# Pass 2 rework: the half-word flip moved from Vector to GpSimd, and convolution statistics aggregated in batches of four pairs

A Trainium2 kernel in raw Bass, reviewed for correctness before it was run.

## The reference

~~~python
import numpy as np
import jax
import jax.numpy as jnp
def _softmax(x, axis=-1):
    return jax.nn.softmax(x, axis=axis)
def _gelu(x):
    return jax.nn.gelu(x, approximate=True)
def _silu(x):
    return jax.nn.silu(x)
def _sigmoid(x):
    return jax.nn.sigmoid(x)
def _layernorm(x, axis=-1, eps=1e-5):
    m = jnp.mean(x, axis=axis, keepdims=True)
    v = jnp.var(x, axis=axis, keepdims=True)
    return (x - m) / jnp.sqrt(v + eps)
def _scatter_add(tgt, idx, src, axis=0):
    return tgt.at[idx].add(src)
def _segment_sum(src, seg, n):
    return jax.ops.segment_sum(src, seg, n)
kernel_name = 'mk_conv_preact_d2_conv_nchw512_25efb1'
def setup_inputs(seed: int = 0):
    np.random.seed(seed)
    _w = jnp.asarray
    def _rec_inputs():
        import jax
        import jax.numpy as jnp
        _gk = jax.random.key(seed)
        x = -0.0001546 + 1 * jax.random.normal(jax.random.fold_in(_gk, 1), (2048, 512, 8, 8), jnp.float32)
        return x
    x = _rec_inputs()
    def _L0_conv_setup():
        import jax, jax.numpy as jnp
        import numpy as np
        _TERMS = [(0, 0, 0, 1), (0, 1, 1, 1), (0, 2, 2, 1), (0, 3, 3, 1), (0, 4, 4, -1), (0, 5, 5, -1), (0, 6, 6, -1), (0, 7, 7, -1), (1, 0, 1, 1), (1, 1, 0, 1), (1, 2, 4, -1), (1, 3, 5, 1), (1, 4, 2, 1), (1, 5, 3, -1), (1, 6, 7, -1), (1, 7, 6, -1), (2, 0, 2, 1), (2, 1, 4, 1), (2, 2, 0, 1), (2, 3, 6, -1), (2, 4, 1, -1), (2, 5, 7, 1), (2, 6, 3, 1), (2, 7, 5, -1), (3, 0, 3, 1), (3, 1, 5, -1), (3, 2, 6, 1), (3, 3, 0, 1), (3, 4, 7, -1), (3, 5, 1, -1), (3, 6, 2, -1), (3, 7, 4, 1), (4, 0, 4, 1), (4, 1, 2, 1), (4, 2, 1, -1), (4, 3, 7, 1), (4, 4, 0, 1), (4, 5, 6, -1), (4, 6, 5, 1), (4, 7, 3, -1), (5, 0, 5, 1), (5, 1, 3, -1), (5, 2, 7, 1), (5, 3, 1, 1), (5, 4, 6, 1), (5, 5, 0, 1), (5, 6, 4, -1), (5, 7, 2, -1), (6, 0, 6, 1), (6, 1, 7, -1), (6, 2, 3, -1), (6, 3, 2, 1), (6, 4, 5, -1), (6, 5, 4, 1), (6, 6, 0, 1), (6, 7, 1, 1), (7, 0, 7, 1), (7, 1, 6, 1), (7, 2, 5, -1), (7, 3, 4, 1), (7, 4, 3, 1), (7, 5, 2, -1), (7, 6, 1, 1), (7, 7, 0, 1)]
        def _clifford_table():
            T = np.zeros((8, 8, 8), dtype=np.float32)
            for k, p, q, s in _TERMS:
                T[k, p, q] = s
            return jnp.asarray(T)
        _T = _clifford_table()
        key = jax.random.key(seed)
        k1, k2 = jax.random.split(key)
        C_in, C_out = (8, 8)
        x = jax.random.normal(k1, (4096, 512, C_in, 8), dtype=jnp.float32)
        weight = jax.random.normal(k2, (C_out, C_in, 8), dtype=jnp.float32) * C_in ** (-0.5)
        bias = jnp.zeros((C_out, 8), dtype=jnp.float32)
        return {'x': x, 'weight': weight, 'bias': bias}
    _L0_conv_all = _L0_conv_setup()
    _L0_conv_in = {k: v for k, v in _L0_conv_all.items() if k in ('weight', 'bias', )}
    del _L0_conv_all
    def _L1_conv_setup():
        import jax, jax.numpy as jnp
        import numpy as np
        from jax import lax
        EPS = 1e-05
        GROUPS = 16
        def _batchnorm(x, gamma, beta):
            m = jnp.mean(x, axis=(0, 2, 3), keepdims=True)
            v = jnp.mean((x - m) ** 2, axis=(0, 2, 3), keepdims=True)
            xhat = (x - m) * lax.rsqrt(v + EPS)
            return xhat * gamma[None, :, None, None] + beta[None, :, None, None]
        @jax.custom_vjp
        def binary_act(x):
            return jnp.sign(x)
        def _ba_fwd(x):
            return (jnp.sign(x), x)
        def _ba_bwd(x, g):
            return (jnp.clip(2.0 - 2.0 * jnp.abs(x), a_min=0.0) * g,)
        binary_act.defvjp(_ba_fwd, _ba_bwd)
        @jax.custom_vjp
        def binary_weight(w):
            return jnp.sign(w)
        def _bw_fwd(w):
            return (jnp.sign(w), w)
        def _bw_bwd(w, g):
            mask = jnp.logical_or(w >= 1.0, w <= -1.0)
            return (jnp.where(mask, 0.0, g),)
        binary_weight.defvjp(_bw_fwd, _bw_bwd)
        def _weight_scale(w):
            co = w.shape[0]
            wf = w.reshape(co, -1)
            bw = wf - jnp.mean(wf, axis=-1, keepdims=True)
            std = jnp.std(wf - jnp.mean(wf, axis=-1, keepdims=True), axis=-1, ddof=1, keepdims=True)
            bw = bw / std
            sw = jnp.mean(jnp.abs(bw), axis=-1).reshape(co, 1, 1, 1)
            return lax.stop_gradient(sw)
        key = jax.random.key(seed)
        ks = jax.random.split(key, 7)
        N, C, H, W = (64, 512, 32, 32)
        k = 3
        x = jax.random.normal(ks[0], (N, C, H, W), dtype=jnp.float32)
        conv_w = jax.random.normal(ks[1], (C, C // GROUPS, k, k), dtype=jnp.float32) * 0.1
        bn1_gamma = jnp.ones((C,), jnp.float32)
        bn1_beta = jnp.zeros((C,), jnp.float32)
        bn2_gamma = jnp.ones((C,), jnp.float32)
        bn2_beta = jnp.zeros((C,), jnp.float32)
        prelu_a = jnp.full((C,), 0.25, jnp.float32)
        return {'x': x, 'conv_w': conv_w, 'bn1_gamma': bn1_gamma, 'bn1_beta': bn1_beta, 'bn2_gamma': bn2_gamma, 'bn2_beta': bn2_beta, 'prelu_a': prelu_a}
    _L1_conv_all = _L1_conv_setup()
    _L1_conv_in = {k: v for k, v in _L1_conv_all.items() if k in ('conv_w', 'bn1_gamma', 'bn1_beta', 'bn2_gamma', 'bn2_beta', 'prelu_a', )}
    del _L1_conv_all
    return {
        "x": x,
        "L0_conv_weight": _L0_conv_in["weight"],
        "L0_conv_bias": _L0_conv_in["bias"],
        "L1_conv_conv_w": _L1_conv_in["conv_w"],
        "L1_conv_bn1_gamma": _L1_conv_in["bn1_gamma"],
        "L1_conv_bn1_beta": _L1_conv_in["bn1_beta"],
        "L1_conv_bn2_gamma": _L1_conv_in["bn2_gamma"],
        "L1_conv_bn2_beta": _L1_conv_in["bn2_beta"],
        "L1_conv_prelu_a": _L1_conv_in["prelu_a"],
    }
def reference(x, L0_conv_weight, L0_conv_bias, L1_conv_conv_w, L1_conv_bn1_gamma, L1_conv_bn1_beta, L1_conv_bn2_gamma, L1_conv_bn2_beta, L1_conv_prelu_a):
    import jax
    import jax.numpy as jnp
    def _L0_conv_ref(x, weight, bias):
        import jax, jax.numpy as jnp
        import numpy as np
        _TERMS = [(0, 0, 0, 1), (0, 1, 1, 1), (0, 2, 2, 1), (0, 3, 3, 1), (0, 4, 4, -1), (0, 5, 5, -1), (0, 6, 6, -1), (0, 7, 7, -1), (1, 0, 1, 1), (1, 1, 0, 1), (1, 2, 4, -1), (1, 3, 5, 1), (1, 4, 2, 1), (1, 5, 3, -1), (1, 6, 7, -1), (1, 7, 6, -1), (2, 0, 2, 1), (2, 1, 4, 1), (2, 2, 0, 1), (2, 3, 6, -1), (2, 4, 1, -1), (2, 5, 7, 1), (2, 6, 3, 1), (2, 7, 5, -1), (3, 0, 3, 1), (3, 1, 5, -1), (3, 2, 6, 1), (3, 3, 0, 1), (3, 4, 7, -1), (3, 5, 1, -1), (3, 6, 2, -1), (3, 7, 4, 1), (4, 0, 4, 1), (4, 1, 2, 1), (4, 2, 1, -1), (4, 3, 7, 1), (4, 4, 0, 1), (4, 5, 6, -1), (4, 6, 5, 1), (4, 7, 3, -1), (5, 0, 5, 1), (5, 1, 3, -1), (5, 2, 7, 1), (5, 3, 1, 1), (5, 4, 6, 1), (5, 5, 0, 1), (5, 6, 4, -1), (5, 7, 2, -1), (6, 0, 6, 1), (6, 1, 7, -1), (6, 2, 3, -1), (6, 3, 2, 1), (6, 4, 5, -1), (6, 5, 4, 1), (6, 6, 0, 1), (6, 7, 1, 1), (7, 0, 7, 1), (7, 1, 6, 1), (7, 2, 5, -1), (7, 3, 4, 1), (7, 4, 3, 1), (7, 5, 2, -1), (7, 6, 1, 1), (7, 7, 0, 1)]
        def _clifford_table():
            T = np.zeros((8, 8, 8), dtype=np.float32)
            for k, p, q, s in _TERMS:
                T[k, p, q] = s
            return jnp.asarray(T)
        _T = _clifford_table()
        wT = jnp.einsum('kpq,oip->oikq', _T.astype(weight.dtype), weight)
        out = jnp.einsum('oikq,biq->bok', wT, x.reshape(-1, *x.shape[-2:]))
        out = out.reshape(*x.shape[:-2], *out.shape[-2:])
        return out + bias
    def _L1_conv_ref(x, conv_w, bn1_gamma, bn1_beta, bn2_gamma, bn2_beta, prelu_a):
        import jax, jax.numpy as jnp
        import numpy as np
        from jax import lax
        EPS = 1e-05
        GROUPS = 16
        def _batchnorm(x, gamma, beta):
            m = jnp.mean(x, axis=(0, 2, 3), keepdims=True)
            v = jnp.mean((x - m) ** 2, axis=(0, 2, 3), keepdims=True)
            xhat = (x - m) * lax.rsqrt(v + EPS)
            return xhat * gamma[None, :, None, None] + beta[None, :, None, None]
        @jax.custom_vjp
        def binary_act(x):
            return jnp.sign(x)
        def _ba_fwd(x):
            return (jnp.sign(x), x)
        def _ba_bwd(x, g):
            return (jnp.clip(2.0 - 2.0 * jnp.abs(x), a_min=0.0) * g,)
        binary_act.defvjp(_ba_fwd, _ba_bwd)
        @jax.custom_vjp
        def binary_weight(w):
            return jnp.sign(w)
        def _bw_fwd(w):
            return (jnp.sign(w), w)
        def _bw_bwd(w, g):
            mask = jnp.logical_or(w >= 1.0, w <= -1.0)
            return (jnp.where(mask, 0.0, g),)
        binary_weight.defvjp(_bw_fwd, _bw_bwd)
        def _weight_scale(w):
            co = w.shape[0]
            wf = w.reshape(co, -1)
            bw = wf - jnp.mean(wf, axis=-1, keepdims=True)
            std = jnp.std(wf - jnp.mean(wf, axis=-1, keepdims=True), axis=-1, ddof=1, keepdims=True)
            bw = bw / std
            sw = jnp.mean(jnp.abs(bw), axis=-1).reshape(co, 1, 1, 1)
            return lax.stop_gradient(sw)
        res = x
        h = _batchnorm(x, bn1_gamma, bn1_beta)
        h = binary_act(h)
        sw = _weight_scale(conv_w)
        bw = binary_weight(conv_w) * sw
        h = lax.conv_general_dilated(h, bw, window_strides=(1, 1), padding=((1, 1), (1, 1)), feature_group_count=GROUPS, dimension_numbers=('NCHW', 'OIHW', 'NCHW'))
        h = _batchnorm(h, bn2_gamma, bn2_beta)
        h = h + res
        a = prelu_a[None, :, None, None]
        return jnp.where(h > 0, h, a * h)
    def _gn(v, G=32, eps=1e-5):
        B_, C_, H_, W_ = v.shape
        g = v.reshape(B_, G, C_ // G, H_, W_)
        m = jnp.mean(g, axis=(2, 3, 4), keepdims=True)
        s = jnp.var(g, axis=(2, 3, 4), keepdims=True)
        return ((g - m) / jnp.sqrt(s + eps)).reshape(v.shape)
    def _ln_c(v, eps=1e-6):
        m = jnp.mean(v, axis=1, keepdims=True)
        s = jnp.var(v, axis=1, keepdims=True)
        return (v - m) / jnp.sqrt(s + eps)
    def _ln_t(v, eps=1e-5):
        m = jnp.mean(v, axis=-1, keepdims=True)
        s = jnp.var(v, axis=-1, keepdims=True)
        return (v - m) / jnp.sqrt(s + eps)
    def _to_tokens(v):
        B_, C_, H_, W_ = v.shape
        return v.reshape(B_, C_, H_ * W_).transpose(0, 2, 1)
    def _from_tokens(t, like):
        B_, C_, H_, W_ = like.shape
        return t.transpose(0, 2, 1).reshape(B_, C_, H_, W_)
    x = x + _L0_conv_ref(_gn(x), L0_conv_weight, L0_conv_bias)
    x = x + _L1_conv_ref(_gn(x), L1_conv_conv_w, L1_conv_bn1_gamma, L1_conv_bn1_beta, L1_conv_bn2_gamma, L1_conv_bn2_beta, L1_conv_prelu_a)
    return x
_drawn_inputs = setup_inputs
def setup_inputs(seed=0):
    import zlib
    import numpy as np
    out = dict(_drawn_inputs(seed))
    spreads = {'L0_conv_bias': (0.0, 0.1),
     'L1_conv_bn1_gamma': (1.0, 0.598),
     'L1_conv_bn1_beta': (0.0, 0.1),
     'L1_conv_bn2_gamma': (1.0, 0.2),
     'L1_conv_bn2_beta': (0.0, 0.407),
     'L1_conv_prelu_a': (0.25, 0.6)}
    factors = {}
    for name, (base, spread) in spreads.items():
        noise = np.random.default_rng([zlib.crc32(name.encode()), seed]).standard_normal(out[name].shape)
        drawn = base * np.exp(spread * noise) if base else spread * noise
        out[name] = jnp.asarray(drawn.astype(out[name].dtype))
    for name, factor in factors.items():
        out[name] = (out[name] * factor).astype(out[name].dtype)
    return out
~~~

## The kernel before

This version passed the check below.

Parts that the change does not touch are left out, as marked.

~~~python
from contextlib import ExitStack
import numpy as np
import concourse.bass as bass
from concourse import mybir
ALU = mybir.AluOpType
ACT = mybir.ActivationFunctionType
F32 = mybir.dt.float32
F16 = mybir.dt.float16
BF16 = mybir.dt.bfloat16
I32 = mybir.dt.int32
I16 = mybir.dt.int16
P = 128
C = 512
S = 64
SIDE = 8
J = C // P
NQ = 4
GC = 16
GROUPS = C // GC
SL = GC * S
FU = NQ * SL
UNIT = NQ * (P // GROUPS)
BANK = 512
PAIRS = GC // 2
HEAD = TAIL = 4
SLOTS = 4
EPS = 1e-5
ST = 6
TAPS = 9
CG = 32
IMG = 16
PACK = 1024.0
WORD = 64.0
HALF16 = 32768
ROOT = 32.0
ON_DVE = 7
RANKS = 6 * 2 * NQ
SIGNS = ['++++----', '+++--+--', '+-+++--+', '+--++-+-', '+-+-++-+', '++---+++', '+++-+-+-', '++-++-++']
def clifford_terms():
    bits = [0, 1, 2, 4, 3, 5, 6, 7]
    table = np.zeros((8, 8, 8), np.float32)
    for k in range(8):
        for q in range(8):
            table[k, bits.index(bits[k] ^ bits[q]), q] = 1.0 if SIGNS[k][q] == "+" else -1.0
    return table
def two_layer_kernel(nc, x, w0, b0, conv_w, g1, be1, g2, be2, prelu_a, ident_in, quarter_in, clif_in, pick_in, out):
    N = x.shape[0]
    B = N // UNIT
    T2 = (B // 2) * J
    T3 = B
    assert B * UNIT == N and B % 4 == 0 and B > HEAD + TAIL
    xb = x.rearrange("(u n m) (g c) h w -> u (m g) n (c h w)", n=NQ, m=4, g=GROUPS)
    ob = out.rearrange("(u n m) (g c) h w -> u (m g) n (c h w)", n=NQ, m=4, g=GROUPS)
    y_dram = nc.dram_tensor("y_scratch", [B, P * FU], F32).ap()
    h_dram = nc.dram_tensor("h_scratch", [B // 2, P * FU], I32).ap()
    bn1_dram = nc.dram_tensor("bn1_scratch", [C, 2], F32).ap()
    bn2_dram = nc.dram_tensor("bn2_scratch", [C, 2], F32).ap()
    y_unit = y_dram.rearrange("b (p f) -> b p f", p=P)
    y_half = y_dram.rearrange("b (p a f) -> b a p f", p=P, a=2)
    y_chan = y_dram.rearrange("b (m k c f) -> b k c m f", m=4, k=J, c=P)
    h_chan = h_dram.rearrange("b (m k c f) -> b k c m f", m=4, k=J, c=P)
    h_half = h_dram.rearrange("b (p a f) -> b a p f", p=P, a=2)
    with ExitStack() as ctx:
        def sb(name, shape, dt=F32):
            return ctx.enter_context(nc.sbuf_tensor(name, shape, dt))
        def sem(name):
            return ctx.enter_context(nc.semaphore(name))
        ring_x = sb("ring_x", [P, SLOTS, FU])
        ring_z = sb("ring_z", [P, 2, FU])
        ring_y = sb("ring_y", [P, 2, FU])
        ring_g = sb("ring_g", [P, SLOTS, SL])
        ring_gT = sb("ring_gT", [P, SLOTS, SL])
        late = sb("late", [P, 2, 2048])
        early = sb("early", [P, GC * P])
        gn = sb("gn", [P, B, 2, NQ])
        h_mv = sb("h_mv", [P, B // 2, J, 2, 2])
        ident = sb("ident", [P, P])
        identb = sb("identb", [P, P], BF16)
        quarter = sb("quarter_sb", [P, P])
        w0_sb = sb("w0_sb", [S, 8])
        W0T = sb("W0T", [P, P])
        ones = sb("ones", [P, P])
        brow = sb("brow", [P, S])
        pick = sb("pick_sb", [P, 9])
        rows_f = sb("rows_f", [P, 4, S])
        rows_b = sb("rows_b", [P, 3, S], BF16)
        rank_lhs = sb("rank_lhs", [P, 2, P], BF16)
        split_all = sb("split", [P, 2, P], BF16)
        split_rest = sb("split_rest", [P, 2, 2, 2 * NQ])
        unit_ones = sb("unit_ones", [P, 2 * NQ])
        wtup = sb("wtup", [P, J, ST])
        wagg = sb("wagg", [P, J, 2])
        wabs = sb("wabs", [P, J])
        wvar = sb("wvar", [P, J])
        wrstd = sb("wrstd", [P, J])
        scale_w = sb("scale_w", [P, J])
        eps = sb("eps", [P, NQ])
# ... lines 98 to 103 left out
        x_r = sb("x_r", [P, SLOTS, NQ])
        x_ms = sb("x_ms", [P, SLOTS, 2, NQ])
        z_agg = sb("z_agg", [P, SLOTS, NQ, 2])
        u_ve = sb("u_ve", [P, 2, NQ])
        u_neg = sb("u_neg", [P, 2, NQ])
        u_r = sb("u_r", [P, SLOTS, NQ])
        u_r2 = sb("u_r2", [P, SLOTS, NQ])
        u_nm = sb("u_nm", [P, SLOTS, NQ])
        cell_d = sb("cell_d", [P, NQ, GC])
        cell_u = sb("cell_u", [P, NQ, GC])
        cell_w = sb("cell_w", [P, NQ, GC])
        cell_e = sb("cell_e", [P, NQ, GC])
        cell_q = sb("cell_q", [P, NQ, GC])
        pivot = sb("pivot", [P, GC])
        acc_e = sb("acc_e", [P, NQ, GC])
        acc_w = sb("acc_w", [P, NQ, GC])
        acc_q = sb("acc_q", [P, NQ, GC])
        bt = sb("bt", [P, 12, GC])
        bn1_q = sb("bn1_q", [GROUPS, GC, 2])
        bn1_c = sb("bn1_c", [P, J, 2])
        h_agg = sb("h_agg", [P, J, 2, 2])
        h_tup = sb("h_tup", [P, 2, 4, ST])
        hb = sb("hb", [P, 10, J, 2])
        hred = sb("hred", [P, B // 2, J, 2])
        bn2_c = sb("bn2_c", [P, J, 2])
        bn2_q = sb("bn2_q", [P, GC, 2])
        scale_l = sb("scale_l", [P, GC])
        minus_b2 = sb("minus_b2", [P, GC])
        one_less = sb("one_less", [P, GC])
        gnb = sb("gnb", [P, SLOTS, 2, 2, NQ])
        split = split_all[:, :, 0:RANKS].rearrange("p k (r m) -> p k r m", r=6)
        diag = early[:, :].rearrange("p (c f) -> p c f", c=GC)
        rank_rhs = early[:, 0:1024].bitcast(BF16).rearrange("p (n f) -> p n f", n=NQ)
        z_tup = early[:, 1024:1792].rearrange("p (s n c t) -> p s n c t", s=SLOTS, n=NQ, c=GC)
        late_16 = late[:, :, :].rearrange("p s f -> p (s f)").bitcast(F16)
        conv_wT = late_16[:, 0:J * TAPS * P].rearrange("p (k t f) -> p k t f", k=J, t=TAPS)
        frame = late_16[:, J * TAPS * P:J * TAPS * P + 2 * IMG * S].rearrange("p (k f) -> p k f", k=2)
        prep_y = ring_y[:, :, :].rearrange("p s f -> p (s f)")
        cw = prep_y[:, 0:J * CG * TAPS].rearrange("p (k f) -> p k f", k=J)
        cw_cent = prep_y[:, 2048:2048 + J * CG * TAPS].rearrange("p (k f) -> p k f", k=J)
        cw_sign = prep_y[:, 4096:4096 + J * TAPS * P // 2].bitcast(BF16).rearrange("p (k t f) -> p k t f", k=J, t=TAPS)
        clif = prep_y[0:S, 6912:6912 + 8 * P].rearrange("p (k f) -> p k f", k=8)
        psT = ctx.enter_context(nc.psum_tensor("psT", [P, 2, SL], F32))
        psV = ctx.enter_context(nc.psum_tensor("psV", [P, 2, SL], F32))
        h_acc = [psT[:, 0, :], psT[:, 1, :], psV[:, 0, :], psV[:, 1, :]]
        def y2_slot(s):
            return ring_x[:, s // 2, 2048 * (s % 2):2048 * (s % 2) + 2048]
        def word_slot(s):
            return ring_x[:, 2, 1024 * s:1024 * s + 1024].bitcast(I32)
        def sign_slot(s):
            return ring_x[:, 3, 1024 * s:1024 * s + 1024].bitcast(F16).rearrange("p (e f) -> p e f", e=2)
        def y3_slot(s):
            return (ring_y if s < 2 else ring_z)[:, s % 2, :].rearrange("p (e c f) -> p e c f", e=2, c=8)
        def h3_slot(s):
            ring = ring_g if s < 2 else ring_gT
            return ring[:, 2 * (s % 2):2 * (s % 2) + 2, :].rearrange("p s f -> p (s f)").bitcast(I32)
        def t_slot(s):
            return ring_x[:, s, :].rearrange("p (c f) -> p c f", c=8)
        def relu_slot(m):
            return late[:, m // 4, BANK * (m % 4):BANK * (m % 4 + 1)]
        def sum_bank(m):
            return h_acc[m // 2][:, BANK * (m % 2):BANK * (m % 2 + 1)]
        def o_slot(s):
            return ring_x[:, 2 + s, :].rearrange("p (e n f) -> p e n f", e=2, n=NQ)
# ... lines 168 to 194 left out
        z_counted = sem("z_counted")
        z_agged = sem("z_agged")
        u_ve_done = sem("u_ve_done")
        u_r_done = sem("u_r_done")
        u_small = sem("u_small")
        y_done = sem("y_done")
        y_stored = [sem(f"y_stored{s}") for s in range(2)]
        cell = sem("cell")
        pivoted = sem("pivoted")
        bn1_step = sem("bn1_step")
        bn1_mean = sem("bn1_mean")
        bn1_var = sem("bn1_var")
        bn1_pow = sem("bn1_pow")
        bn1_ready = sem("bn1_ready")
        bn1_out = sem("bn1_out")
        bn1_in = sem("bn1_in")
        y2_loaded = [sem(f"y2_loaded{s}") for s in range(SLOTS)]
        signed = sem("signed")
        packed = sem("packed")
        conv_done = sem("conv_done")
        unpacked = sem("unpacked")
        flipped = sem("flipped")
        h_counted = sem("h_counted")
        h_agged = sem("h_agged")
        h_kept = sem("h_kept")
        h_stored = [sem(f"h_stored{s}") for s in range(SLOTS)]
        bn2_step = sem("bn2_step")
        bn2_pow = sem("bn2_pow")
        bn2_ready = sem("bn2_ready")
        bn2_out = sem("bn2_out")
        bn2_in = sem("bn2_in")
        y3_loaded = [sem(f"y3_loaded{s}") for s in range(SLOTS)]
        h3_loaded = [sem(f"h3_loaded{s}") for s in range(SLOTS)]
        bn2_scaled = sem("bn2_scaled")
        gn_copied = sem("gn_copied")
        affine_done = sem("affine_done")
        relu_done = sem("relu_done")
        x1_rebuilt = sem("x1_rebuilt")
        combined = sem("combined")
        diag_done = sem("diag_done")
        fused = sem("fused")
        added = sem("added")
        out_stored = [sem(f"out_stored{s}") for s in range(2)]
        def rounds(eng, body, total, head=HEAD):
            loops = (total - head - TAIL) // SLOTS
            for c in range(head):
                body(0, c)
            with eng.Fori(0, loops) as i:
                for c in range(head, head + SLOTS):
                    body(i, c)
            for c in range(head, head + TAIL):
                body(loops, c)
        def from_round(i, c, n):
            return not (isinstance(i, int) and SLOTS * i + c < n)
        def until(i, c, n):
            return not (isinstance(i, int) and SLOTS * i + c >= n)
        def row(ap, b):
            if isinstance(b, int):
                return ap[b]
            one = ap[bass.ds(b, 1)]
            return one.rearrange("a p f -> (a p) f") if len(one.shape) == 3 else one.rearrange(
                "a p n f -> (a p) n f")
        N_CONST = 15
        SCALES = 8
        CELLS = 8
# ... lines 260 to 262 left out
        def _(sp):
# ... lines 264 to 268 left out
            for dst, src in ((ident[:, :], ident_in), (quarter[:, :], quarter_in), (clif, clif_in),
# ... lines 270 to 275 left out
                             (w0_sb[:, :], w0.rearrange("o i p -> (i p) o"))):
                sp.dma_start(dst, src, allow_slow_non_contiguous=True).then_inc(const_loaded, 16)
            sp.wait_ge(cleared, 1)
            sp.dma_start(brow[0:1, :], b0.rearrange("(a o) k -> a (o k)", a=1)).then_inc(const_loaded, 16)
# ... lines 280 to 297 left out
            def load_y2(i, c):
                s = c % SLOTS
                pair = 2 * (i + c // J)
                for e in range(2):
                    sp.dma_start(y2_slot(s)[:, 1024 * e:1024 * (e + 1)].rearrange("p (m f) -> p m f", m=4),
                                 row(y_chan[:, c % J], pair + e)).then_inc(y2_loaded[s], 16)
            sp.wait_ge(evicted, 4 * (B - 2))
            sp.wait_ge(y_stored[0], 16)
# ... lines 306 to 315 left out
            sp.dma_start(bn1_c[:, :, :], bn1_dram.rearrange("(k p) s -> p k s", p=P),
                         allow_slow_non_contiguous=True).then_inc(bn1_in, 16)
            for s in range(2):
                sp.wait_ge(y_stored[s], 16 * (B // 2))
            def store_h(i, c):
                t = SLOTS * i + c
                sp.wait_ge(flipped, t + 1)
                sp.dma_start(row(h_chan[:, c % J], i + c // J),
                             word_slot(c % SLOTS).rearrange("p (m f) -> p m f", m=4)).then_inc(h_stored[c % SLOTS], 16)
            def pass2(i, c):
                t = SLOTS * i + c
                if until(i, c, T2 - SLOTS):
# ... lines 328 to 345 left out
            for s in range(SLOTS):
                sp.wait_ge(h_stored[s], 16 * (T2 // SLOTS))
            sp.wait_ge(bn2_ready, 1)
            sp.dma_start(bn2_dram.rearrange("(k p) s -> p k s", p=P), bn2_c[:, :, :],
                         allow_slow_non_contiguous=True).then_inc(bn2_out, 16)
            sp.wait_ge(bn2_out, 16)
            for m in range(4):
# ... lines 353 to 373 left out
        def _(pool):
# ... lines 375 to 410 left out
            def u_scale(i, c):
                b, s = SLOTS * i + c, c % SLOTS
                kept = gn[:, b, :, :] if isinstance(b, int) else gn[:, bass.ds(b, 1), :, :].rearrange(
                    "p a m n -> p (a m) n")
                pool.wait_ge(z_agged, 4 * b + 4)
                pool.tensor_tensor(u_ve[:, c % 2, :], z_agg[:, s, :, 1], eps[:, :], ALU.add).then_inc(u_ve_done, 1)
                pool.tensor_scalar(u_neg[:, c % 2, :], z_agg[:, s, :, 0], -1.0, None, ALU.mult).then_inc(u_ve_done, 1)
                pool.tensor_copy(kept[:, 0, :], z_agg[:, s, :, 0])
                pool.wait_ge(u_ve_done, 2 * b + 1)
# ... lines 420 to 427 left out
            def cells(i, c):
# ... lines 429 to 438 left out
                pool.wait_ge(cell, done + 3)
                if isinstance(b, int) and b == 0:
                    pool.tensor_copy(pivot[:, :], cell_u[:, 0, :]).then_inc(pivoted, 1)
                    pool.wait_ge(pivoted, 1)
# ... lines 443 to 451 left out
            def pass1(i, c):
                if until(i, c, B - 1):
                    x_scale(i, c + 1)
                if from_round(i, c, 2):
                    cells(i, c - 2)
                if from_round(i, c, 1):
                    u_scale(i, c - 1)
                    for j in range(NQ):
                        normalise_z(i, c - 1, j)
            rounds(pool, pass1, B)
            last = (B - SLOTS) // SLOTS
            cells(last, SLOTS - 2)
            u_scale(last, SLOTS - 1)
            cells(last, SLOTS - 1)
            for j in range(NQ):
                normalise_z(last, SLOTS - 1, j)
            pool.wait_ge(bn1_step, 15)
            pool.tensor_tensor(bt[0:GROUPS, 9, :], bt[0:GROUPS, 8, :], minus_half[0:GROUPS, :], ALU.pow).then_inc(bn1_pow, 1)
            for ch in range(GC):
                last = pool.tensor_scalar(diag[:, ch, :], ident[:, :], one_less[:, ch:ch + 1], None, ALU.mult)
            last.then_inc(diag_done, 1)
            pool.wait_ge(bn2_step, BN2_VE)
            pool.tensor_tensor(hb[:, 7, :, 0], hb[:, 6, :, 0], minus_half[:, 0:J], ALU.pow).then_inc(bn2_pow, 1)
        @block.scalar
        def _(act):
            act.wait_ge(const_loaded, 16 * N_CONST)
            act.wait_ge(cleared, 1)
            for g in range(P // CG):
                rows = slice(CG * g, CG * g + CG)
                act.activation(cw_sign[rows, :, :, rows],
                               cw[rows, :, :].rearrange("p k (i t) -> p k t i", t=TAPS), ACT.Sign).then_inc(cw_signed, 1)
            act.wait_ge(w_centred, J)
            for k in range(J):
                act.activation(cw_cent[:, k, :], cw_cent[:, k, :], ACT.Abs,
                               accum_out=wabs[:, k:k + 1]).then_inc(w_abs_done, 1)
            def copy_turned(i, c, n):
                step = 4 * (SLOTS * i + c) + n
                act.wait_ge(turned, step + 1)
                if from_round(i, c, 1) or n >= SLOTS:
                    act.wait_ge(mixed, step - 3)
                act.activation(ring_gT[:, n % SLOTS, :], psT[:, n % 2, :], ACT.Copy).then_inc(gT_done, 1)
            def x_mean(i, c, j):
                s = c % SLOTS
# ... lines 495 to 518 left out
            def pass1(i, c):
                for j in range(NQ):
                    ahead = until(i, c, B - 2)
                    if ahead:
                        x_mean(i, c + 2, j)
                    if j == 3 and until(i, c, B - 1):
                        copy_rank(i, c + 1)
                    if j > 0 and ahead:
                        x_square(i, c + 2, j - 1)
                    elif j == 0 and until(i, c, B - 1):
                        x_square(i, c + 1, NQ - 1)
                    if j < 2 or until(i, c, B - 1):
                        copy_turned(i, c, j + 2)
            rounds(act, pass1, B)
            def take_sign(i, c):
                t, s = SLOTS * i + c, c % SLOTS
# ... lines 535 to 542 left out
            def unpack(i, c):
                t, s = SLOTS * i + c, c % SLOTS
                act.wait_ge(conv_done, t + 1)
                if from_round(i, c, SLOTS):
                    act.wait_ge(h_stored[s], 16 * (i + c // SLOTS))
                    act.wait_ge(h_counted, t - 3)
                act.activation(word_slot(s).rearrange("p (n a b) -> p a n b", n=IMG, a=SIDE),
                               h_acc[s].rearrange("p (a n b) -> p a n b", n=IMG, a=SIDE),
                               ACT.Copy, bias=float(HALF16), scale=WORD).then_inc(unpacked, 1)
            act.wait_ge(bn1_in, 16)
            def pass2(i, c):
                take_sign(i, c)
                if from_round(i, c, 2):
# ... lines 556 to 587 left out
        def _(dve):
# ... lines 589 to 607 left out
            for k in range(J):
                step(dve.bn_stats(wtup[:, k, :], cw[:, k, :]))
                step(dve.bn_aggr(wagg[:, k, :], wtup[:, k, :]))
                dve.tensor_scalar(cw_cent[:, k, :], cw[:, k, :], wagg[:, k, 0:1], None,
                                  ALU.subtract).then_inc(w_centred, 1)
            dve.tensor_scalar(wvar[:, :], wagg[:, :, 1], taken / (taken - 1), None, ALU.mult).then_inc(w_var_done, 1)
            dve.wait_ge(w_rstd_done, 1)
            dve.wait_ge(w_abs_done, J)
# ... lines 616 to 632 left out
            part = rows_f[:, 3, :]
            step(dve.tensor_scalar(part, rows_b[:, 0, :], pick[:, 2:3], None, ALU.mult))
            for n in (1, 2):
                step(dve.scalar_tensor_tensor(out=part, in0=rows_b[:, n, :], scalar=pick[:, 2 + n:3 + n], in1=part,
                                              op0=ALU.mult, op1=ALU.add))
            for n in range(NQ):
                dve.tensor_scalar(rank_rhs[:, n, :].rearrange("p (r f) -> p r f", f=S),
                                  part.unsqueeze(1).to_broadcast([P, BANK // S, S]), pick[:, 5 + n:6 + n], None,
                                  ALU.mult).then_inc(rank_ready, 1)
            for k in range(J):
# ... lines 643 to 653 left out
            def z_stat(i, c, j):
                s = c % SLOTS
                if j == 0 and from_round(i, c, SLOTS):
                    dve.wait_ge(cell, CELLS * (SLOTS * i + c - 3))
                dve.wait_ge(evicted, 4 * (SLOTS * i + c) + j + 1)
                for r in range(PAIRS):
                    last = dve.bn_stats(z_tup[:, s, j, 2 * r:2 * r + 2, :].rearrange("p h t -> p (h t)"),
                                        ring_z[:, c % 2, SL * j + 2 * S * r:SL * j + 2 * S * (r + 1)].rearrange(
                                            "p (h s) -> p s h", h=2))
                last.then_inc(z_counted, 1)
            def z_aggregate(i, c, j):
                s = c % SLOTS
                dve.bn_aggr(z_agg[:, s, j, :], z_tup[:, s, j, :, :].rearrange("p c t -> p (c t)")).then_inc(z_agged, 1)
            def slice_before(i, c, j, n):
                return (i, c, j - n) if j >= n else (i, c - 1, j - n + NQ)
            def pass1(i, c):
                b = SLOTS * i + c
                for j in range(NQ):
                    counted = j > 1 or from_round(i, c, 1)
                    if counted:
                        dve.wait_ge(z_counted, 4 * b + j - 1)
                    evict(i, c, j)
                    if counted:
                        z_aggregate(*slice_before(i, c, j, 2))
                    if j > 0 or from_round(i, c, 1):
                        z_stat(*slice_before(i, c, j, 1))
            rounds(dve, pass1, B)
            last = (B - SLOTS) // SLOTS
            z_stat(last, SLOTS - 1, NQ - 1)
# ... lines 683 to 691 left out
            step(dve.tensor_tensor(cell_u[:, 0:2, :], acc_q[:, 0:2, :], acc_q[:, 2:4, :], ALU.add), bn1_step, done)
            step(dve.tensor_tensor(cell_e[:, 0, :], cell_u[:, 0, :], cell_u[:, 1, :], ALU.add), bn1_step, done)
            step(dve.tensor_tensor(cell_e[:, 1, :], cell_w[:, 0, :], cell_w[:, 1, :], ALU.add), bn1_step, done)
            step(dve.scalar_tensor_tensor(out=bt[:, 1, :], in0=cell_e[:, 0, :], scalar=float(S), in1=cell_e[:, 1, :],
                                          op0=ALU.mult, op1=ALU.add), bn1_step, done)
            step(dve.tensor_scalar(bt[:, 2, :], bt[:, 0, :], 1.0 / count, None, ALU.mult), bn1_step, done)
            step(dve.tensor_tensor(bt[:, 3, :], bt[:, 2, :], pivot[:, :], ALU.add), bn1_step, done)
            step(dve.tensor_tensor(bt[:, 4, :], bt[:, 2, :], bt[:, 2, :], ALU.mult), bn1_step, done)
            step(dve.scalar_tensor_tensor(out=bt[:, 5, :], in0=bt[:, 1, :], scalar=1.0 / (count * S), in1=bt[:, 4, :],
                                          op0=ALU.mult, op1=ALU.subtract), bn1_step, done)
            dve.wait_ge(bn1_mean, 1)
            step(dve.tensor_tensor(bt[:, 6, :], bt[:, 3, :], psT[:, 0, 0:GC], ALU.subtract), bn1_step, done)
            step(dve.tensor_tensor(bt[:, 7, :], bt[:, 6, :], bt[:, 6, :], ALU.mult), bn1_step, done)
            step(dve.tensor_tensor(bt[:, 10, :], bt[:, 7, :], bt[:, 5, :], ALU.add), bn1_step, done)
            dve.wait_ge(bn1_var, 1)
            few = slice(0, GROUPS)
            step(dve.tensor_scalar(bt[few, 8, :], psT[few, 1, 0:GC], EPS, None, ALU.add), bn1_step, done)
            dve.wait_ge(bn1_pow, 1)
            step(dve.tensor_tensor(bn1_q[:, :, 0], gb1[:, 0, :], bt[few, 9, :], ALU.mult), bn1_step, done)
            step(dve.tensor_tensor(bt[few, 11, :], psT[few, 0, 0:GC], bn1_q[:, :, 0], ALU.mult), bn1_step, done)
            dve.tensor_tensor(bn1_q[:, :, 1], gb1[:, 1, :], bt[few, 11, :], ALU.subtract).then_inc(bn1_ready, 1)
            def pack(i, c):
                t = SLOTS * i + c
                dve.wait_ge(signed, 2 * t + 2)
                if from_round(i, c, 2):
                    dve.wait_ge(conv_done, t - 1)
                dve.scalar_tensor_tensor(out=frame[:, c % 2, :], in0=sign_slot(c % 2)[:, 1], scalar=PACK,
                                         in1=sign_slot(c % 2)[:, 0], op0=ALU.mult, op1=ALU.add).then_inc(packed, 1)
            def flip(i, c):
                dve.wait_ge(unpacked, SLOTS * i + c + 1)
                words = word_slot(c % SLOTS)
                dve.tensor_scalar(words, words, HALF16, None, ALU.bitwise_xor).then_inc(flipped, 1)
            def h_stat(i, c):
                dve.wait_ge(flipped, SLOTS * i + c + 1)
                parts = word_slot(c % SLOTS).bitcast(I16)
                for q in range(4):
                    last = dve.bn_stats(h_tup[:, c % 2, q, :], parts[:, BANK * q:BANK * (q + 1)])
                last.then_inc(h_counted, 1)
            def h_aggregate(i, c):
                for e in range(2):
                    last = dve.bn_aggr(h_agg[:, c % J, e, :], h_tup[:, c % 2, :, 3 * e:3 * e + 3])
                last.then_inc(h_agged, 1)
            def h_keep(i, c):
                pair = i + c // J
                dve.wait_ge(h_agged, SLOTS * i + c + 1)
                to = h_mv[:, pair] if isinstance(pair, int) else h_mv[:, bass.ds(pair, 1)].rearrange("p a k e m -> p (a k) e m")
                dve.tensor_scalar(to, h_agg[:, :, :, :], 1.0, None, ALU.mult).then_inc(h_kept, 1)
            def pass2(i, c):
                if from_round(i, c, 3):
                    flip(i, c - 3)
                if from_round(i, c, 8) and c % J == 0:
                    dve.wait_ge(h_kept, i + c // J - 1)
                if from_round(i, c, 4):
                    dve.wait_ge(h_counted, SLOTS * i + c - 3)
                pack(i, c)
                if from_round(i, c, 4):
                    h_aggregate(i, c - 4)
                if from_round(i, c, 3):
                    h_stat(i, c - 3)
                if from_round(i, c, 4) and c % J == J - 1:
                    h_keep(i, c - 4)
            rounds(dve, pass2, T2, 2 * HEAD)
            last = (T2 - SLOTS) // SLOTS
            for c in range(1, SLOTS):
                flip(last, c)
            for c in range(SLOTS):
                if c > 0:
                    h_stat(last, c)
                else:
                    dve.wait_ge(h_kept, last)
                dve.wait_ge(h_counted, SLOTS * last + c + 1)
                h_aggregate(last, c)
            h_keep(last, SLOTS - 1)
            done = [0]
            n2 = B // 2
            dve.wait_ge(h_kept, n2)
            means, variances = (h_mv[:, :, :, :, m].rearrange("p u k e -> p k e u") for m in range(2))
            step(dve.tensor_reduce(hb[:, 0, :, :], means, mybir.AxisListType.X, ALU.add), bn2_step, done)
            step(dve.tensor_reduce(hb[:, 1, :, :], variances, mybir.AxisListType.X, ALU.add), bn2_step, done)
            step(dve.tensor_scalar(hb[:, 2, :, :], hb[:, 0, :, :], 1.0 / n2, None, ALU.mult), bn2_step, done)
            step(dve.tensor_tensor(hred[:, :, :, :].rearrange("p u k e -> p u (k e)"),
                                   h_mv[:, :, :, :, 0].rearrange("p u k e -> p u (k e)"),
                                   hb[:, 2, :, :].rearrange("p k e -> p (k e)").unsqueeze(1).to_broadcast([P, n2, 2 * J]),
                                   ALU.subtract), bn2_step, done)
            step(dve.tensor_tensor(hred[:, :, :, :], hred[:, :, :, :], hred[:, :, :, :], ALU.mult), bn2_step, done)
            step(dve.tensor_reduce(hb[:, 3, :, :], hred[:, :, :, :].rearrange("p u k e -> p k e u"),
                                   mybir.AxisListType.X, ALU.add), bn2_step, done)
            step(dve.tensor_tensor(hb[:, 4, :, :], hb[:, 1, :, :], hb[:, 3, :, :], ALU.add), bn2_step, done)
            step(dve.tensor_scalar(hb[:, 2, :, 0], hb[:, 2, :, 0], 1.0 / WORD, None, ALU.mult), bn2_step, done)
            step(dve.tensor_scalar(hb[:, 4, :, 0], hb[:, 4, :, 0], 1.0 / (WORD * WORD), None, ALU.mult), bn2_step, done)
            step(dve.tensor_tensor(hb[:, 5, :, 0], hb[:, 2, :, 0], hb[:, 2, :, 1], ALU.add), bn2_step, done)
            step(dve.tensor_tensor(hb[:, 5, :, 1], hb[:, 2, :, 0], hb[:, 2, :, 1], ALU.subtract), bn2_step, done)
            step(dve.tensor_tensor(hb[:, 8, :, 0], hb[:, 4, :, 0], hb[:, 4, :, 1], ALU.add), bn2_step, done)
            step(dve.tensor_tensor(hb[:, 8, :, 1], hb[:, 5, :, 1], hb[:, 5, :, 1], ALU.mult), bn2_step, done)
            step(dve.tensor_scalar(hb[:, 9, :, 0], hb[:, 8, :, 0], 0.5 / n2, None, ALU.mult), bn2_step, done)
            step(dve.scalar_tensor_tensor(out=hb[:, 9, :, 1], in0=hb[:, 8, :, 1], scalar=0.25, in1=hb[:, 9, :, 0],
                                          op0=ALU.mult, op1=ALU.add), bn2_step, done)
            step(dve.tensor_tensor(hb[:, 8, :, 0], scale_w[:, :], scale_w[:, :], ALU.mult), bn2_step, done)
            step(dve.tensor_tensor(hb[:, 9, :, 0], hb[:, 9, :, 1], hb[:, 8, :, 0], ALU.mult), bn2_step, done)
            step(dve.tensor_scalar(hb[:, 6, :, 0], hb[:, 9, :, 0], EPS, None, ALU.add), bn2_step, done)
            assert done[0] == BN2_VE, done
            dve.wait_ge(bn2_pow, 1)
            step(dve.tensor_tensor(hb[:, 8, :, 1], gb2[:, 0, :], scale_w[:, :], ALU.mult), bn2_step, done)
            step(dve.tensor_tensor(bn2_c[:, :, 0], hb[:, 8, :, 1], hb[:, 7, :, 0], ALU.mult), bn2_step, done)
            step(dve.tensor_scalar(hb[:, 5, :, 0], hb[:, 5, :, 0], 0.5, None, ALU.mult), bn2_step, done)
            step(dve.tensor_tensor(hb[:, 5, :, 1], hb[:, 5, :, 0], bn2_c[:, :, 0], ALU.mult), bn2_step, done)
            dve.tensor_tensor(bn2_c[:, :, 1], gb2[:, 1, :], hb[:, 5, :, 1], ALU.subtract).then_inc(bn2_ready, 1)
            dve.wait_ge(bn2_in, 64)
            dve.tensor_scalar(minus_b2[:, :], bn2_q[:, :, 1], -1.0, None, ALU.mult).then_inc(bn2_scaled, 1)
            dve.tensor_scalar(scale_l[:, :], bn2_q[:, :, 0], 1.0 / WORD, None, ALU.mult).then_inc(bn2_scaled, 1)
            dve.wait_ge(bn2_scaled, 2)
            def copy_gn(i, c):
                t = SLOTS * i + c
                unit = 2 * (2 * i + c // 2)
                stats = gn[:, unit:unit + 2, :, :] if isinstance(unit, int) else gn[:, bass.ds(unit, 2), :, :]
                if from_round(i, c, SLOTS):
                    dve.wait_ge(x1_rebuilt, t - 3)
                dve.tensor_scalar(gnb[:, c % SLOTS, :, :, :], stats, 1.0, None, ALU.mult).then_inc(gn_copied, 1)
            def affine(i, c):
                t, s = SLOTS * i + c, c % SLOTS
                dve.wait_ge(y3_loaded[s], 32 * (i + c // SLOTS + 1))
                dve.wait_ge(h3_loaded[s], 16 * (i + c // SLOTS + 1))
                if from_round(i, c, 2):
                    dve.wait_ge(added, 8 * t - 8)
                parts = h3_slot(s).bitcast(I16).rearrange("p (c f e) -> p e c f", c=8, e=2)
                for m in range(8):
                    ch = 8 * (c % 2) + m
                    for e in range(2):
                        scale = scale_l[:, ch:ch + 1] if e == 0 else bn2_q[:, ch, 0:1]
                        last = dve.scalar_tensor_tensor(out=t_slot(c % 2)[:, m, 256 * e:256 * (e + 1)], in0=parts[:, e, m, :],
                                                        scalar=scale, in1=y3_slot(s)[:, e, m, :], op0=ALU.mult, op1=ALU.add)
                last.then_inc(affine_done, 1)
# ... lines 824 to 849 left out
        def _(pe):
# ... lines 851 to 881 left out
            pe.matmul(psV[:, 1, 0:S], ones[:, :], W0T[:, 0:S], start=True, stop=True)
            pe.matmul(psV[:, 1, S:2 * S], ones[:, :], brow[:, :], start=True, stop=True).then_inc(rows_summed, 1)
            pe.wait_ge(cw_signed, P // CG)
            turned_w = psV[:, 0, :].bitcast(BF16)
# ... lines 886 to 910 left out
            pe.wait_ge(bn1_step, 11)
            pe.matmul(psT[:, 0, 0:GC], quarter[:, :], bt[:, 3, :], start=True, stop=True).then_inc(bn1_mean, 1)
            pe.wait_ge(bn1_step, 14)
            pe.matmul(psT[:, 1, 0:GC], quarter[:, :], bt[:, 10, :], start=True, stop=True).then_inc(bn1_var, 1)
            pe.wait_ge(bn1_ready, 1)
            taps = sorted(range(TAPS), key=lambda tap: tap != TAPS // 2)
            def inside(first, count, shift):
                return range(max(first, -shift), min(first + count, SIDE - shift))
            def pass2(i, c):
                t, s = SLOTS * i + c, c % SLOTS
                pe.wait_ge(packed, t + 1)
                if from_round(i, c, SLOTS):
                    pe.wait_ge(unpacked, t - 3)
                rows = frame[:, c % 2, :].rearrange("p (r b) -> p r b", b=SIDE)
                sums = h_acc[s].rearrange("p (r b) -> p r b", b=SIDE)
# ... lines 926 to 935 left out
            def pass3(i, c):
                t, s = SLOTS * i + c, c % SLOTS
                pe.wait_ge(x1_rebuilt, t + 1)
                for m in range(8):
                    if from_round(i, c, 1):
                        pe.wait_ge(added, 8 * t + m - 7)
                    if m == ON_DVE:
                        pe.matmul(sum_bank(m), ident[:, :], y3_slot(s)[:, :, m, :],
                                  start=True, stop=True).then_inc(combined, 1)
                        continue
                    pe.wait_ge(relu_done, 8 * t + m + 1)
                    pe.matmul(sum_bank(m), ident[:, :], y3_slot(s)[:, :, m, :],
                              start=True, stop=False)
                    pe.matmul(sum_bank(m), diag[:, 8 * (c % 2) + m, :], relu_slot(m),
                              start=False, stop=True).then_inc(combined, 1)
            rounds(pe, pass3, T3)
_NAMES = ["x", "L0_conv_weight", "L0_conv_bias", "L1_conv_conv_w", "L1_conv_bn1_gamma", "L1_conv_bn1_beta",
# ... lines 953 to 966 left out
def kernel(**inputs):
# ... lines 968 to 972 left out
    args = [nc.dram_tensor(n, a.shape, mybir.dt.from_np(a.dtype), kind="ExternalInput").ap()
            for n, a in arrays.items()]
    out = nc.dram_tensor("out", inputs["x"].shape, F32, kind="ExternalOutput").ap()
# ... lines 976 to 979 left out
~~~

## The change

The change takes work off the Vector engine in the convolution pass. The sign-bit flip of each packed word becomes a GpSimd subtraction of 32768 on the low half-words, read as uint16 and written as int16. Batch-norm tuples are now collected for four image pairs per channel block and aggregated once per sixteen steps, so `bn_aggr` and the copy into `h_mv` run four times less often. The Vector loop is unrolled to sixteen steps, and the final reduction runs over 16 batches instead of 64 pairs.

~~~diff
--- before.py
+++ after.py
@@ -8,8 +8,9 @@
 F16 = mybir.dt.float16
 BF16 = mybir.dt.bfloat16
 I32 = mybir.dt.int32
 I16 = mybir.dt.int16
+U16 = mybir.dt.uint16
 P = 128
 C = 512
 S = 64
 SIDE = 8
@@ -32,8 +33,9 @@
 PACK = 1024.0
 WORD = 64.0
 HALF16 = 32768
 ROOT = 32.0
+BATCH = 4
 ON_DVE = 7
 RANKS = 6 * 2 * NQ
 SIGNS = ['++++----', '+++--+--', '+-+++--+', '+--++-+-', '+-+-++-+', '++---+++', '+++-+-+-', '++-++-++']
 def clifford_terms():
@@ -47,9 +49,9 @@
     N = x.shape[0]
     B = N // UNIT
     T2 = (B // 2) * J
     T3 = B
-    assert B * UNIT == N and B % 4 == 0 and B > HEAD + TAIL
+    assert B * UNIT == N and B % (2 * BATCH) == 0 and B > HEAD + TAIL
     xb = x.rearrange("(u n m) (g c) h w -> u (m g) n (c h w)", n=NQ, m=4, g=GROUPS)
     ob = out.rearrange("(u n m) (g c) h w -> u (m g) n (c h w)", n=NQ, m=4, g=GROUPS)
     y_dram = nc.dram_tensor("y_scratch", [B, P * FU], F32).ap()
     h_dram = nc.dram_tensor("h_scratch", [B // 2, P * FU], I32).ap()
@@ -72,9 +74,9 @@
         ring_gT = sb("ring_gT", [P, SLOTS, SL])
         late = sb("late", [P, 2, 2048])
         early = sb("early", [P, GC * P])
         gn = sb("gn", [P, B, 2, NQ])
-        h_mv = sb("h_mv", [P, B // 2, J, 2, 2])
+        h_mv = sb("h_mv", [P, B // 2 // BATCH, J, 2, 2])
         ident = sb("ident", [P, P])
         identb = sb("identb", [P, P], BF16)
         quarter = sb("quarter_sb", [P, P])
         w0_sb = sb("w0_sb", [S, 8])
@@ -121,11 +123,11 @@
         bt = sb("bt", [P, 12, GC])
         bn1_q = sb("bn1_q", [GROUPS, GC, 2])
         bn1_c = sb("bn1_c", [P, J, 2])
         h_agg = sb("h_agg", [P, J, 2, 2])
-        h_tup = sb("h_tup", [P, 2, 4, ST])
+        h_tup = sb("h_tup", [P, J, BATCH, 4, ST])
         hb = sb("hb", [P, 10, J, 2])
-        hred = sb("hred", [P, B // 2, J, 2])
+        hred = sb("hred", [P, B // 2 // BATCH, J, 2])
         bn2_c = sb("bn2_c", [P, J, 2])
         bn2_q = sb("bn2_q", [P, GC, 2])
         scale_l = sb("scale_l", [P, GC])
         minus_b2 = sb("minus_b2", [P, GC])
@@ -212,8 +214,9 @@
         signed = sem("signed")
         packed = sem("packed")
         conv_done = sem("conv_done")
         unpacked = sem("unpacked")
+        flip_begun = sem("flip_begun")
         flipped = sem("flipped")
         h_counted = sem("h_counted")
         h_agged = sem("h_agged")
         h_kept = sem("h_kept")
@@ -469,8 +472,14 @@
             pool.tensor_tensor(bt[0:GROUPS, 9, :], bt[0:GROUPS, 8, :], minus_half[0:GROUPS, :], ALU.pow).then_inc(bn1_pow, 1)
             for ch in range(GC):
                 last = pool.tensor_scalar(diag[:, ch, :], ident[:, :], one_less[:, ch:ch + 1], None, ALU.mult)
             last.then_inc(diag_done, 1)
+            def flip(i, c):
+                pool.wait_ge(unpacked, SLOTS * i + c + 1)
+                pool.sem_inc(flip_begun)
+                halves = [word_slot(c % SLOTS).bitcast(kind).rearrange("p (f e) -> p e f", e=2)[:, 0] for kind in (I16, U16)]
+                pool.tensor_scalar(halves[0], halves[1], -float(HALF16), None, ALU.add).then_inc(flipped, 1)
+            rounds(pool, flip, T2, 2 * HEAD)
             pool.wait_ge(bn2_step, BN2_VE)
             pool.tensor_tensor(hb[:, 7, :, 0], hb[:, 6, :, 0], minus_half[:, 0:J], ALU.pow).then_inc(bn2_pow, 1)
         @block.scalar
         def _(act):
@@ -709,62 +718,60 @@
             dve.wait_ge(bn1_pow, 1)
             step(dve.tensor_tensor(bn1_q[:, :, 0], gb1[:, 0, :], bt[few, 9, :], ALU.mult), bn1_step, done)
             step(dve.tensor_tensor(bt[few, 11, :], psT[few, 0, 0:GC], bn1_q[:, :, 0], ALU.mult), bn1_step, done)
             dve.tensor_tensor(bn1_q[:, :, 1], gb1[:, 1, :], bt[few, 11, :], ALU.subtract).then_inc(bn1_ready, 1)
+            WIDE = SLOTS * BATCH
             def pack(i, c):
-                t = SLOTS * i + c
+                t = WIDE * i + c
                 dve.wait_ge(signed, 2 * t + 2)
-                if from_round(i, c, 2):
+                if not (isinstance(i, int) and t < 2):
                     dve.wait_ge(conv_done, t - 1)
                 dve.scalar_tensor_tensor(out=frame[:, c % 2, :], in0=sign_slot(c % 2)[:, 1], scalar=PACK,
                                          in1=sign_slot(c % 2)[:, 0], op0=ALU.mult, op1=ALU.add).then_inc(packed, 1)
-            def flip(i, c):
-                dve.wait_ge(unpacked, SLOTS * i + c + 1)
-                words = word_slot(c % SLOTS)
-                dve.tensor_scalar(words, words, HALF16, None, ALU.bitwise_xor).then_inc(flipped, 1)
             def h_stat(i, c):
-                dve.wait_ge(flipped, SLOTS * i + c + 1)
+                dve.wait_ge(flipped, WIDE * i + c + 1)
                 parts = word_slot(c % SLOTS).bitcast(I16)
                 for q in range(4):
-                    last = dve.bn_stats(h_tup[:, c % 2, q, :], parts[:, BANK * q:BANK * (q + 1)])
+                    last = dve.bn_stats(h_tup[:, c % J, c // J, q, :], parts[:, BANK * q:BANK * (q + 1)])
                 last.then_inc(h_counted, 1)
-            def h_aggregate(i, c):
+            def h_aggregate(k):
+                tuples = h_tup[:, k, :, :, :].rearrange("p a q t -> p (a q) t")
                 for e in range(2):
-                    last = dve.bn_aggr(h_agg[:, c % J, e, :], h_tup[:, c % 2, :, 3 * e:3 * e + 3])
+                    last = dve.bn_aggr(h_agg[:, k, e, :], tuples[:, :, 3 * e:3 * e + 3])
                 last.then_inc(h_agged, 1)
-            def h_keep(i, c):
-                pair = i + c // J
-                dve.wait_ge(h_agged, SLOTS * i + c + 1)
-                to = h_mv[:, pair] if isinstance(pair, int) else h_mv[:, bass.ds(pair, 1)].rearrange("p a k e m -> p (a k) e m")
+            def h_keep(batch):
+                to = h_mv[:, batch] if isinstance(batch, int) else h_mv[:, bass.ds(batch, 1)].rearrange("p a k e m -> p (a k) e m")
+                dve.wait_ge(h_agged, J * batch + J)
                 dve.tensor_scalar(to, h_agg[:, :, :, :], 1.0, None, ALU.mult).then_inc(h_kept, 1)
-            def pass2(i, c):
-                if from_round(i, c, 3):
-                    flip(i, c - 3)
-                if from_round(i, c, 8) and c % J == 0:
-                    dve.wait_ge(h_kept, i + c // J - 1)
-                if from_round(i, c, 4):
-                    dve.wait_ge(h_counted, SLOTS * i + c - 3)
+            def pass2(i, c, begun=True):
+                t = WIDE * i + c
+                lag = begun or c >= 3
+                if begun and c == 3:
+                    dve.wait_ge(h_counted, t - 3)
                 pack(i, c)
-                if from_round(i, c, 4):
-                    h_aggregate(i, c - 4)
-                if from_round(i, c, 3):
+                if begun and c == 3:
+                    for k in range(J):
+                        h_aggregate(k)
+                if lag and c >= 3:
                     h_stat(i, c - 3)
-                if from_round(i, c, 4) and c % J == J - 1:
-                    h_keep(i, c - 4)
-            rounds(dve, pass2, T2, 2 * HEAD)
-            last = (T2 - SLOTS) // SLOTS
-            for c in range(1, SLOTS):
-                flip(last, c)
-            for c in range(SLOTS):
-                if c > 0:
-                    h_stat(last, c)
-                else:
-                    dve.wait_ge(h_kept, last)
-                dve.wait_ge(h_counted, SLOTS * last + c + 1)
-                h_aggregate(last, c)
-            h_keep(last, SLOTS - 1)
+                elif lag:
+                    h_stat(i - 1, c - 3 + WIDE)
+                if begun and c == 4:
+                    h_keep(i - 1)
+            loops = T2 // WIDE
+            for c in range(WIDE):
+                pass2(0, c, False)
+            with dve.Fori(1, loops) as i:
+                for c in range(WIDE):
+                    pass2(i, c)
+            for c in range(WIDE - 3, WIDE):
+                h_stat(loops - 1, c)
+            dve.wait_ge(h_counted, T2)
+            for k in range(J):
+                h_aggregate(k)
+            h_keep(loops - 1)
             done = [0]
-            n2 = B // 2
+            n2 = B // 2 // BATCH
             dve.wait_ge(h_kept, n2)
             means, variances = (h_mv[:, :, :, :, m].rearrange("p u k e -> p k e u") for m in range(2))
             step(dve.tensor_reduce(hb[:, 0, :, :], means, mybir.AxisListType.X, ALU.add), bn2_step, done)
             step(dve.tensor_reduce(hb[:, 1, :, :], variances, mybir.AxisListType.X, ALU.add), bn2_step, done)
~~~

## The check

The check is the build for the chip, then a run in the instruction-level simulator with its race detector on. The run must end, and the outputs must be finite and agree with the reference within bounds. The ways it can end:

A. it passes
B. a data race: two accesses to the same memory (SBUF, PSUM or DRAM) that nothing orders, a PSUM bank conflict among them
C. a semaphore race: a wait that different increments can meet, or an increment or clear that is not ordered with a wait and can change what the wait sees
D. deadlock or hang: instructions wait on each other for ever, whether the build finds the cycle, the simulator stops, or the run times out
E. NaN or inf turns up in an output or on the way
F. wrong values: finite, but they differ from the reference by more than the check allows
G. a read of memory that was never written or still holds another tile's data, or an access out of bounds
H. the build refuses the kernel: no space, an operand or instruction that the hardware rules do not allow, or a check of the builder such as low-precision accumulation
I. the chip stops the program with an error

## The review, before the run

Sizes: N = 2048 gives B = 128, T2 = 256, WIDE = 16 and `loops` = 16. The new assertion `B % (2 * BATCH) == 0` holds.

**Flip on GpSimd, values.** A word is e1·65536 + e0·64 + 32768 with |e0| ≤ 288. The low half therefore lies in 14336..51200, and subtracting 32768 gives ±18432, exact in fp32 and within int16. The high half is untouched, as under the old xor. The uint16 source and int16 destination have identical addresses.

**Flip, ordering.**
- ACT writes the slot, and GpSimd waits `unpacked >= t+1`.
- SP's store and DVE's `h_stat` both wait `flipped >= t+1`.
- ACT's next write of the slot waits `h_stored[s]` and `h_counted >= t-3`, and both of those follow the flip.
- `rounds(pool, flip, T2, 2 * HEAD)` covers 8 + 61·4 + 4 = 256 flips.
- In pass 3, `o_slot(0)` reuses this memory on DVE, which by then has waited for all 256 flips and for the stored words through `bn2_in`.

`flip_begun` is incremented and never waited on. It is odd, but no wait can race with it.

**Counts.**
- `h_stat` runs 13 times in the first trip, 16 times in each of 15 trips, and 3 times in the tail: 256.
- Aggregation in trip i waits `h_counted >= 16i`, which is exactly batch i-1.
- `h_agged` reaches 4i, matching `J * batch + J` for batch i-1.
- `h_kept` ends at 15 + 1 = 16 = `n2`.
- The number of `bn2_step` increments is unchanged, so `BN2_VE` still holds.

**Deadlock.** `h_stat(t-3)` needs flip t-3, then `unpack(t-3)`, then `h_counted >= t-6`. DVE has already issued `h_stat` up to t-4, so the chain closes. `pack` waits only on `signed` and on `conv_done` for step t-2.

**Shapes and space.** The `h_tup` index (c % 4, c // 4) covers all 16 cells, including c = 13..15 from the previous trip. `tuples[:, :, 3*e:3*e+3]` is [P, 16, 3], the old form with more tuples. `bass.ds(i - 1, 1)` spans 0..14 of 16. `h_tup` grows by 1344 bytes per partition, while `h_mv` and `hred` shrink by 4608.

**Numerics.** Equal counts per batch make mean of means, and variance plus spread of means, exact algebra with n2 = 16.

**`h_agg` reuse.** The old wait on `h_kept` is gone. `h_keep(i-1)` at c = 4 is followed by `h_stat(i, 2)` to `h_stat(i, 15)`. The next aggregation waits `h_counted >= 16(i+1)`. Completion of those later in-order instructions covers the read.

**`h_tup` reuse, least trusted.** It now has one copy per channel block. At c = 3 the code runs `for k in range(J): h_aggregate(k)` and then `h_stat(i, 0)`, which overwrites `h_tup[:, 0, 0]`, read moments earlier by `h_aggregate(0)`.

The only wait between them is `flipped >= 16i+1`. It depends on `pack(16i)` and older Vector work, never on the aggregates. At c = 4, `h_stat(i, 1)` likewise overwrites `h_tup[:, 1, 0]` before `h_keep` waits on `h_agged`. The earlier `h_counted` wait covers the tuple writes, not these reads.

The old code alternated two `h_tup` slots, and a wait on an `h_stat` issued after the aggregate always came before reuse. It also waited on its own `h_kept` before overwriting `h_agg`. Those guards suggest that a write after a read on one engine needs a completion wait here.

The Trainium skill's page "VectorE: DVE Perf Modes" says the pipeline drain does not make a same-engine read after a write safe. It does not settle this opposite direction. In-order execution would probably give right values on silicon, but a detector that orders only through observed completion would report trip i = 1, c = 3. A wait on `h_agged` before that `h_stat`, or a second `h_tup` copy, would close it.

Chances: A 0.41, B 0.48, C 0.02, D 0.03, E 0.01, F 0.02, G 0.01, H 0.02, I 0.00.

Forecast: B

## The result

The version failed with a data race.

~~~text
RaceCondition: Single-core race (core 0)
WRITE(h_tup) without proper synchronization with prior op READ(h_tup) which is DVE instruction #5271, but this WRITE is only synchronized with DVE instructions through #5269.
Prior Instruction I-3555 : DVE BNStatsAggregate out=[dt.float32@h_agg_set:[[16, 128], [1, 2]]] in=[dt.float32@h_tup_set:[[384, 128], [6, 16], [1, 3]]] 
Current Instruction I-3564 : DVE BNStats wait:S[flipped]>=R[DVE_tmp_3513] out=[dt.float32@h_tup_set:[[384, 128], [1, 6]]] in=[dt.int16@ring_x_set+16384:[[32768, 128], [1, 512]]] 
~~~

## The repair

A later version passed the same check. Against the failing version:

~~~diff
--- before.py
+++ after.py
@@ -741,22 +741,26 @@
             def h_keep(batch):
                 to = h_mv[:, batch] if isinstance(batch, int) else h_mv[:, bass.ds(batch, 1)].rearrange("p a k e m -> p (a k) e m")
                 dve.wait_ge(h_agged, J * batch + J)
                 dve.tensor_scalar(to, h_agg[:, :, :, :], 1.0, None, ALU.mult).then_inc(h_kept, 1)
             def pass2(i, c, begun=True):
                 t = WIDE * i + c
                 lag = begun or c >= 3
                 if begun and c == 3:
                     dve.wait_ge(h_counted, t - 3)
+                if begun and c == 5:
+                    dve.wait_ge(h_kept, i)
                 pack(i, c)
                 if begun and c == 3:
                     for k in range(J):
                         h_aggregate(k)
+                if begun and c == 3:
+                    dve.wait_ge(h_agged, J * i)
                 if lag and c >= 3:
                     h_stat(i, c - 3)
                 elif lag:
                     h_stat(i - 1, c - 3 + WIDE)
                 if begun and c == 4:
                     h_keep(i - 1)
             loops = T2 // WIDE
             for c in range(WIDE):
                 pass2(0, c, False)
~~~

## Which parts matter

Each of these was run through the same check:

- only the part of the repair at lines 750 to 750 (from `pack(i, c)`) of the failing version: failed with a data race, as before
- only the part of the repair at lines 754 to 754 (from `if lag and c >= 3:`) of the failing version: passed the check

## Why

**The access pair.** The tool's operands identify both instructions. The read is a `BNStatsAggregate` of `h_tup` with pattern `[6, 16], [1, 3]` and no offset: all 16 tuples of channel block 0, half `e = 0`. That is the first `bn_aggr` of `h_aggregate(0)`.

The write is a `BNStats` of six floats at `h_tup` offset 0, so block 0, batch cell 0, `q = 0`. Its input is `ring_x_set+16384` in int16 elements. `word_slot(0)` begins at `ring_x[:, 2, 0]`, which is 2 · 4096 floats, or 16384 int16 elements. Slot 0 with cell 0 makes it the first `bn_stats` of `h_stat(i, 0)`. Its wait takes a register, so it lies inside `dve.Fori(1, loops)`.

**The lines.** In `pass2`, the step `c == 3` runs these lines:

- `dve.wait_ge(h_counted, t - 3)`
- `pack(i, c)`
- `for k in range(J): h_aggregate(k)`
- `h_stat(i, c - 3)`

`h_tup = sb("h_tup", [P, J, BATCH, 4, ST])` has one copy per channel block. The new batch's first tuple therefore lands where the aggregates have just read the old batch.

**What orders them.** Two waits are in reach.

- `h_counted >= 16i` is met by the statistics of the old batch, which were issued before the aggregates.
- `flipped >= 16i + 1` follows from `unpacked`, the matmuls and `pack(16i)`, which is again older Vector work.

Neither depends on the aggregates having finished.

**The numbers.** The message says the write is ordered only through #5269, while the read is #5271. This fits the code. The last `bn_stats` covered by `h_counted` is #5269, `pack` is #5270, and the first aggregate is #5271. The fit assumes that only engine instructions are numbered.

The same gap exists one step later. At `c == 4`, `h_stat(i, 1)` overwrites block 1 before `h_keep` reaches `dve.wait_ge(h_agged, J * batch + J)`. The message names the first pair.

**Why the earlier version passed.** `h_tup` then alternated two slots by `c % 2`. The `h_counted` wait in front of `pack` covered the previous step's `h_stat`, which was issued after the aggregate that had read the slot now being reused. Batching removed both the second slot and that spacing.

**The repair.** The line that counts is `dve.wait_ge(h_agged, J * i)`, placed after the aggregates and before `h_stat(i, 0)`. By then trips 1 to i have issued 4i calls of `h_aggregate`, each with one increment, so the wait is met exactly when all of them have completed. It also covers blocks 1 to 3, which are rewritten at `c == 4` to `c == 6`. Alone, it passed the check. It is a cure, because it orders the write after completion of the reads.

The other part, `dve.wait_ge(h_kept, i)` at `c == 5`, concerns reuse of `h_agg`. Alone, it failed with a data race as before, and the check passes without it. In code order, `h_agg` is already protected: the next trip's `h_counted` wait covers statistics issued after `h_keep`.

**Not settled.** The message does not name the trip. The cost of the added stall was not measured. Giving `h_tup` a second copy instead is not run.

## On a chip

Nothing shown demonstrates harm on a chip. The Trainium skill's page "VectorE: DVE Perf Modes" measures stale data for a same-engine read after a write with no semaphore, and reports that one intervening Vector instruction removes it. It does not cover a write after a read; here the reported read and write have seven further aggregates between them in code order, so correct values seem likely, but the evidence does not prove it.

## The review in hindsight

The review was right, and named the pair that the tool reported. The deciding step was to ask what the wait in front of the overwrite depends on: "The only wait between them is `flipped >= 16i+1`. It depends on `pack(16i)` and older Vector work, never on the aggregates." It added that "The earlier `h_counted` wait covers the tuple writes, not these reads," which is the limit at #5269 in the message.

It was also helped by comparing the guards of the version that passed, where a wait on a later `h_stat` always preceded reuse of a slot.

Its clearance of `h_agg`, "Completion of those later in-order instructions covers the read," is borne out by the run that passed with the `h_agged` wait alone. Of its two remedies, the wait on `h_agged` is the one that passed; the second copy of `h_tup` is not run.

The step it named, `c = 3`, is confirmed by the operands. The trip it named, `i = 1`, is the first in which the pair occurs in code order, but the message does not state it.

## What to carry to other kernels

When work is batched, list for each buffer whose number of copies changes the last read by each engine or DMA before its reuse, and find a wait or an explicit drain that cannot be passed until that read, or for an in-order compute engine a later compute instruction on it, has completed. For a DMA read, look for that DMA's own completion. A wait on the producer of the old data does not cover the consumer that came after it. This check demanded such a wait or drain here even though reader and writer sit on one in-order engine. Where a completion semaphore already exists, as `h_agged` did, check that its wait stands before the first overwrite and not one step after it.
